# A change to a kernel

A Trainium2 kernel in raw Bass. Each change is traced through the code before it is run; then its result is given, and at the end why.

## The inputs

From the reference program:

~~~python
kernel_name = 'mk_rec_standalone_d1_rec_r8_704400'
_drawn_inputs = setup_inputs
def setup_inputs(seed: int=0):
    np.random.seed(seed)
    _w = jnp.asarray
    def _rec_inputs():
        import jax
        import jax.numpy as jnp
        _rk = jax.random.key(seed)
        r_inputs = -0.00103678 + 1.00048 * jax.random.normal(jax.random.fold_in(_rk, 1), (512, 40, 16), jnp.float32)
        return r_inputs
    r_inputs = _rec_inputs()
    def _L0_rec_setup():
        import jax, jax.numpy as jnp
        import numpy as np
        B, M, D = (256, 40, 16)
        UNITS = [100, 100, 100]
        W_SCALE = 0.05
        key = jax.random.key(seed)
        ks = jax.random.split(key, 6)
        inputs = jax.random.normal(ks[0], (B, M, D), dtype=jnp.float32)
        W0 = jax.random.normal(ks[1], (M, M, UNITS[0]), dtype=jnp.float32) * W_SCALE
        W1 = jax.random.normal(ks[2], (M, UNITS[0], UNITS[1]), dtype=jnp.float32) * W_SCALE
        W2 = jax.random.normal(ks[3], (M, UNITS[1], UNITS[2]), dtype=jnp.float32) * W_SCALE
        b0 = jnp.zeros((UNITS[0],), dtype=jnp.float32)
        b1 = jnp.zeros((UNITS[1],), dtype=jnp.float32)
        b2 = jnp.zeros((UNITS[2],), dtype=jnp.float32)
        lin_w = jax.random.normal(ks[4], (sum(UNITS), 1), dtype=jnp.float32) * W_SCALE
        lin_b = jnp.zeros((1,), dtype=jnp.float32)
        return {'inputs': inputs, 'W0': W0, 'W1': W1, 'W2': W2, 'b0': b0, 'b1': b1, 'b2': b2, 'lin_w': lin_w, 'lin_b': lin_b}
    _L0_rec_all = _L0_rec_setup()
    _L0_rec_in = {k: v for k, v in _L0_rec_all.items() if k in ('W0', 'W1', 'W2', 'b0', 'b1', 'b2', 'lin_w', 'lin_b')}
    del _L0_rec_all
    return {'r_inputs': r_inputs, 'L0_rec_W0': _L0_rec_in['W0'], 'L0_rec_W1': _L0_rec_in['W1'], 'L0_rec_W2': _L0_rec_in['W2'], 'L0_rec_b0': _L0_rec_in['b0'], 'L0_rec_b1': _L0_rec_in['b1'], 'L0_rec_b2': _L0_rec_in['b2'], 'L0_rec_lin_w': _L0_rec_in['lin_w'], 'L0_rec_lin_b': _L0_rec_in['lin_b']}
def setup_inputs(seed=0):
    import zlib
    import numpy as np
    out = dict(_drawn_inputs(seed))
    spreads = {'L0_rec_b0': (0.0, 0.1), 'L0_rec_b1': (0.0, 0.292), 'L0_rec_b2': (0.0, 0.294)}
    factors = {}
    for name, (base, spread) in spreads.items():
        noise = np.random.default_rng([zlib.crc32(name.encode()), seed]).standard_normal(out[name].shape)
        drawn = base * np.exp(spread * noise) if base else spread * noise
        out[name] = jnp.asarray(drawn.astype(out[name].dtype))
    for name, factor in factors.items():
        out[name] = (out[name] * factor).astype(out[name].dtype)
    return out
~~~

## The kernel

This version passes the check below.

~~~python
from contextlib import ExitStack
import concourse.bass as bass
from concourse import mybir
B, M, D = 512, 40, 16
H = 100
F = M + 1
J = H + 1
T = 3
C = (F // 2 + 1) // T
P = F + 1
K = T * P
U = D // 2
N = 2 * B
NCH = U * C
SLOTS = 2 * C
LAG = 8
BODY = 2 * C
PRODUCT_AT = 20
C1_AT = 3 * C - LAG
VP = 4
VK = M // VP
VW = 1024
QT = 32
CONST_ROW = M // 4
GI = 5
LOWER = F // 2 + 1
UPPER = F - LOWER
NG = 5
GW = 1024
LAST = (F - 2 * GI * (NG - 1)) * J
W1_CUTS = (0, 1, 2, 3, NG)
DR = 64
LEFT = 2 * (C - 1)
RIGHT = P + T - 1 + C - 1 - F
DW = LEFT + F + RIGHT
DS = 6
WC_CUTS = (0, 1, 3, C)
WQ_CUTS = (0, 2, C)
PREP_CUTS = (0, 2, 4, C)
PREP_AT = (10, 12)
GATHER_AT = 8
GATHER = [(side, t, piece) for piece in range(len(WQ_CUTS) - 1) for t in range(T) for side in range(2)]
LOW_AT = 64
SW = 128 + C - 1
WARM = 20
E_AT = 0
Z_AT = E_AT + DR
ROW_AT = Z_AT + 2 * QT - 1
HOT_AT = ROW_AT + J
B2_AT = HOT_AT + QT
LB_AT = B2_AT + 1
SEL_AT = LB_AT + 1
SMALL = SEL_AT + SW
def build(nc, xa, xw, w0_pairs, w1x, w2h, small, out):
    fp32, f32r = mybir.dt.float32, mybir.dt.float32r
    ALU, ACT = mybir.AluOpType, mybir.ActivationFunctionType
    with ExitStack() as ctx:
        def sb(name, shape, dt=fp32):
            return ctx.enter_context(nc.sbuf_tensor(name, shape, dt))
        def sem(name):
            return ctx.enter_context(nc.semaphore(name))
        z_high = sb("z_high", [128, SLOTS, N], f32r)
        z_low = sb("z_low", [128, SLOTS, N], f32r)
        xb_z = sb("xb_z", [128, C, N])
        x_a = sb("x_a", [128, 2, N])
        wc_high = sb("wc_high", [128, C * J], f32r)
        wc_low = sb("wc_low", [128, C * J], f32r)
        wq_high = sb("wq_high", [128, C * J], f32r)
        wq_low = sb("wq_low", [128, C * J], f32r)
        pair_sb = sb("pair_sb", [128, 2 * C * J])
        w2_d = sb("w2_d", [128, VP * VW])
        w1_post = sb("w1_post", [128, (NG - 1) * GW + LAST])
        small_sb = sb("small_sb", [128, SMALL])
        select_r = sb("select_r", [K, SW], f32r)
        v_rows = sb("v_rows", [128, J])
        v_sb = sb("v_sb", [J, DR])
        const_sb = sb("const_sb", [1, 1])
        ones = sb("ones", [J, 1])
        warm_sb = sb("warm_sb", [128, B], mybir.dt.bfloat16)
        acc = sb("acc", [J, N])
        out_sb = sb("out_sb", [1, B])
        spread = small_sb[:, E_AT:E_AT + DR]
        lw3 = small_sb[0:H, Z_AT + QT - 1:Z_AT + QT]
        lw2_row = small_sb[0:H, ROW_AT:ROW_AT + J]
        lw2_hot = small_sb[0:H, HOT_AT:HOT_AT + QT]
        b2 = small_sb[0:H, B2_AT:B2_AT + 1]
        linb = small_sb[0:1, LB_AT:LB_AT + 1]
        select_sb = small_sb[0:K, SEL_AT:SEL_AT + SW]
        w0_sides = pair_sb.ap().rearrange("p (c s j) -> p c s j", s=2, j=J)
        q_sides = pair_sb.ap().rearrange("p (s n) -> p s n", s=2)
        x_split = z_high[:, SLOTS - 1, :]
        c1_sb = [w1_post[0:J, i * N:(i + 1) * N] for i in range(2)]
        prod = w1_post[0:J, 2 * N:3 * N]
        c1_ps = [ctx.enter_context(nc.psum_tensor(f"c1_ps{i}", [128, N], fp32)) for i in range(2)]
        q_ps = [ctx.enter_context(nc.psum_tensor(f"q_ps{i}", [128, N], fp32)) for i in range(2)]
        sel_ps = (q_ps[0], c1_ps[1])
        warm_ps = q_ps[1][:, 0:B]
        v_ps = q_ps[1][:, 0:J]
        vt_ps = q_ps[1][0:J, B:B + DR]
        const_ps = q_ps[1][0:1, N - 1:N]
        d_ps = [q_ps[1][:, i * B:i * B + GI * J] for i in range(2)]
        out_ps = c1_ps[0][0:1, 0:B]
        d_dram = nc.dram_tensor("d_dram", [DR, DW * J], fp32, kind="Internal")
        xb_loaded = [sem(f"xb_loaded{c}") for c in range(C)]
        xa_loaded = [sem(f"xa_loaded{i}") for i in range(2)]
        w0_loaded = [sem(f"w0_loaded{i}") for i in range(len(WC_CUTS) - 1)]
        w1_loaded = [sem(f"w1_loaded{i}") for i in range(len(W1_CUTS) - 1)]
        w2_loaded = [sem(f"w2_loaded{i}") for i in range(VP)]
        small_loaded, selected = sem("small_loaded"), sem("selected")
        d_stored, d_stored_pool = sem("d_stored"), sem("d_stored_pool")
        dpair_loaded = [sem(f"dpair_loaded{i}") for i in range(len(WQ_CUTS) - 1)]
        out_stored = sem("out_stored")
        v_multiplied, v_rows_copied = sem("v_multiplied"), sem("v_rows_copied")
        v_turned, v_copied = sem("v_turned"), sem("v_copied")
        const_done = sem("const_done")
        const_copied, select_rounded = sem("const_copied"), sem("select_rounded")
        dgroup_done, dgroup_copied = sem("dgroup_done"), sem("dgroup_copied")
        dgroup_copied_dve = sem("dgroup_copied_dve")
        wc_sums, wc_highs, wc_ready = sem("wc_sums"), sem("wc_highs"), sem("wc_ready")
        wq_sums, wq_highs, wq_ready = sem("wq_sums"), sem("wq_highs"), sem("wq_ready")
        last_sums, last_highs, last_ready = sem("last_sums"), sem("last_highs"), sem("last_ready")
        filled, equals_cleared = sem("filled"), sem("equals_cleared")
        z_done, high_done, low_done = sem("z_done"), sem("high_done"), sem("low_done")
        c1_done, c1_psum_free, c1_copied = sem("c1_done"), sem("c1_psum_free"), sem("c1_copied")
        z_slots_free, q_psum_free = sem("z_slots_free"), sem("q_psum_free")
        xa_high, xa_split = sem("xa_high"), sem("xa_split")
        acc_done = sem("acc_done")
        last_q_done = sem("last_q_done")
        last_done, total_done, out_ready = sem("last_done"), sem("total_done"), sem("out_ready")
        block = ctx.enter_context(nc.Block())
        def gather_d(eng, side, t, piece):
            c0 = max(WQ_CUTS[piece], 1 if side == 1 and t == 0 else 0)
            c1 = WQ_CUTS[piece + 1]
            a, b = LEFT - (C - 1) * t, LEFT + t + c0
            row, column, c_step = (a, b, 1) if side == 0 else (b, a, DW)
            src = bass.AP(tensor=d_dram, offset=(row * DW + column) * J,
                          ap=[[(DW + 1) * J, P], [c_step * J, c1 - c0], [1, J]])
            eng.dma_start(q_sides[P * t:P * (t + 1), side, c0 * J:c1 * J].rearrange("p (c j) -> p c j", j=J), src
                         ).then_inc(dpair_loaded[piece], 16)
        def store_d(eng, upper, column, first, n, stored, rows=(0, DR)):
            r0, r1 = rows
            eng.dma_start(d_dram[r0:r1, column * J:(column + n) * J],
                         w2_d[DR * upper + r0:DR * upper + r1, first * J:(first + n) * J]).then_inc(stored, 16)
        def chunks(tile, c0, c1):
            return tile[0:K, c0 * J:c1 * J].rearrange("p (c j) -> p c j", j=J)
        @block.sync
        def _(sp):
            def load_xa(u, par):
                sp.dma_start(x_a[:, par, :], xa[:, bass.ds(u * N, N)]).then_inc(xa_loaded[par], 16)
            def load_xb(u, c):
                sp.dma_start(xb_z[:, c, :], xw[c:c + 128, bass.ds(u * N, N)]).then_inc(xb_loaded[c], 16)
            def load_w0(i):
                cols = slice(WC_CUTS[i] * 2 * J, WC_CUTS[i + 1] * 2 * J)
                sp.dma_start(pair_sb[:, cols], w0_pairs[:, cols]).then_inc(w0_loaded[i], 16)
            def load_w2(i):
                cols = slice(i * VW, (i + 1) * VW)
                sp.dma_start(w2_d[:, cols], w2h[:, cols]).then_inc(w2_loaded[i], 16)
            def load_w1(i):
                cols = slice(W1_CUTS[i] * GW, min(W1_CUTS[i + 1] * GW, (NG - 1) * GW + LAST))
                sp.dma_start(w1_post[:, cols], w1x[:, cols]).then_inc(w1_loaded[i], 16)
            load_xa(0, 0)
            load_xb(0, 0)
            load_w0(0)
            sp.dma_start(small_sb[:, :], small).then_inc(small_loaded, 16)
            for i in range(1, len(WC_CUTS) - 1):
                load_w0(i)
            for i in range(VP):
                load_w2(i)
            for i in range(len(W1_CUTS) - 1):
                load_w1(i)
            load_xa(1, 1)
            for c in range(2):
                sp.wait_ge(low_done, c + 1)
                load_xb(1, c)
            sp.wait_ge(dgroup_copied, 1)
            sp.wait_ge(dgroup_copied_dve, 1)
            store_d(sp, 0, LEFT, 0, 2 * GI, d_stored)
            store_d(sp, 1, LEFT + LOWER, 0, 2 * GI, d_stored)
            store_d(sp, 0, LEFT + F, 0, RIGHT, d_stored, (32, DR))
            sp.wait_ge(dgroup_copied, 2)
            sp.wait_ge(dgroup_copied_dve, 2)
            store_d(sp, 0, LEFT + 2 * GI, 2 * GI, 2 * GI, d_stored)
            store_d(sp, 1, LEFT + LOWER + 2 * GI, 2 * GI, 2 * GI, d_stored)
            sp.wait_ge(dgroup_copied, 3)
            store_d(sp, 0, LEFT + 4 * GI, 4 * GI, LOWER - 4 * GI, d_stored)
            sp.wait_ge(equals_cleared, 1)
            sp.wait_ge(d_stored, 16 * DS)
            sp.wait_ge(d_stored_pool, 16)
            for side, t, piece in GATHER:
                if piece == 1 and (side, t) == (0, 0):
                    sp.wait_ge(low_done, 3)
                    load_xb(1, 2)
                if side == 0 or piece > 0:
                    gather_d(sp, side, t, piece)
            for c in range(3, C):
                sp.wait_ge(low_done, c + 1)
                load_xb(1, c)
            with sp.Fori(0, U // 2 - 1) as it:
                for par in range(2):
                    u = it * 2 + (2 + par)
                    sp.wait_ge(z_done, (it * 2 + (1 + par)) * C)
                    load_xa(u, par)
                    for c in range(C):
                        sp.wait_ge(low_done, (it * 2 + (1 + par)) * C + (c + 1))
                        load_xb(u, c)
            sp.wait_ge(out_ready, 1)
            sp.dma_start(out, out_sb[:, :]).then_inc(out_stored, 16)
            sp.wait_ge(out_stored, 16)
        @block.vector
        def _(dve):
            def form(it, m):
                u, c = divmod(m, C)
                dve.wait_ge(xa_loaded[u % 2], it * 16 + 16 * (u // 2 + 1))
                if 0 < m < C:
                    dve.wait_ge(selected, m)
                    x_b = sel_ps[m % 2][0:K, :]
                else:
                    dve.wait_ge(xb_loaded[c], it * 32 + 16 * (u if c > 0 else u + 1))
                    x_b = xb_z[0:K, c, :]
                nc.vector.tensor_tensor(xb_z[0:K, c, :], x_a[0:K, u % 2, :], x_b, ALU.mult).then_inc(z_done, 1)
            def split(it, m):
                c = m % C
                dve.wait_ge(high_done, it * BODY + (m + 1))
                dve.wait_ge(z_slots_free, it * BODY + (m + 1))
                nc.vector.tensor_tensor(z_low[0:K, m % SLOTS, :], xb_z[0:K, c, :],
                                        z_high[0:K, m % SLOTS, :].bitcast(fp32), ALU.subtract).then_inc(low_done, 1)
            def product(it, u):
                dve.wait_ge(z_slots_free, it * BODY + (SLOTS + C * (u + 1)))
                dve.wait_ge(c1_copied, it * 2 + (u + 1))
                dve.wait_ge(acc_done, it * 2 + (u + 1))
                nc.vector.tensor_tensor(prod, q_ps[u % 2][0:J, :], c1_sb[u % 2], ALU.mult).then_inc(q_psum_free, 1)
                dve.wait_ge(q_psum_free, it * 2 + (u + 3))
                nc.vector.tensor_tensor(acc[:, :], acc[:, :], prod, ALU.add).then_inc(acc_done, 1)
            def last_product(cols):
                nc.vector.tensor_tensor(prod[:, cols], q_ps[1][0:J, cols], c1_sb[1][:, cols],
                                        ALU.mult).then_inc(last_done, 1)
            def split_x():
                dve.wait_ge(xa_high, 1)
                nc.vector.tensor_tensor(x_split[LOW_AT:K], x_a[LOW_AT:K, 0, :], x_split[LOW_AT:K].bitcast(fp32),
                                        ALU.subtract).then_inc(xa_split, 1)
            def copy_d(g):
                dve.wait_ge(dgroup_done, g + 1)
                nc.vector.tensor_copy(w2_d[:, g * GI * J:(g + 1) * GI * J], d_ps[g % 2]).then_inc(dgroup_copied_dve, 1)
            def first_weights(i):
                cols = slice(PREP_CUTS[i] * J, PREP_CUTS[i + 1] * J)
                dve.wait_ge(dpair_loaded[i], 16 * sum(g[2] == i for g in GATHER))
                nc.vector.tensor_tensor(q_sides[0:K, 0, cols], q_sides[0:K, 0, cols], q_sides[0:K, 1, cols],
                                        ALU.add).then_inc(wq_sums, 1)
                dve.wait_ge(wq_sums, i + 1)
                nc.vector.tensor_copy(wq_high[0:K, cols], q_sides[0:K, 0, cols]).then_inc(wq_highs, 1)
                dve.wait_ge(wq_highs, i + 1)
                nc.vector.tensor_tensor(wq_low[0:K, cols], q_sides[0:K, 0, cols], wq_high[0:K, cols].bitcast(fp32),
                                        ALU.subtract).then_inc(wq_ready, 1)
            def products(it, m0):
                for m in range(m0, m0 + BODY):
                    if m == 5:
                        copy_d(1)
                    form(it, m)
                    if m == 5:
                        copy_d(3)
                    if m == 0:
                        split_x()
                        split(it, 0)
                    if m >= PRODUCT_AT and (m - PRODUCT_AT) % C == 0:
                        product(it, (m - PRODUCT_AT) // C)
                    if m > 1:
                        split(it, m - 1)
                    if m in PREP_AT:
                        first_weights(PREP_AT.index(m))
            products(0, 0)
            with dve.Fori(0, NCH // BODY - 1) as it:
                products(it, BODY)
            split(0, NCH - 1)
            product(0, U - 2)
            dve.wait_ge(acc_done, U)
            nc.vector.tensor_tensor(acc[:, 0:B], acc[:, 0:B], acc[:, B:N], ALU.add).then_inc(acc_done, 1)
            dve.wait_ge(c1_copied, U)
            dve.wait_ge(last_q_done, 1)
            last_product(slice(0, B))
            dve.wait_ge(last_done, 1)
            dve.wait_ge(acc_done, U + 1)
            nc.vector.tensor_tensor(acc[:, 0:B], acc[:, 0:B], prod[:, 0:B], ALU.add).then_inc(acc_done, 1)
            dve.wait_ge(last_q_done, 2)
            last_product(slice(B, B + B // 2))
            last_product(slice(B + B // 2, N))
        @block.scalar
        def _(act):
            def round_high(it, m):
                act.wait_ge(z_done, it * BODY + (m + 1))
                act.wait_ge(z_slots_free, it * BODY + (m + 1))
                nc.scalar.activation(z_high[0:K, m % SLOTS, :], xb_z[0:K, m % C, :], ACT.Copy).then_inc(high_done, 1)
            def copy_c1(it, u):
                act.wait_ge(c1_done, it * 2 + (u + 1))
                if u >= 1:
                    act.wait_ge(q_psum_free, it * 2 + (u + 1))
                nc.scalar.activation(c1_sb[u % 2], c1_ps[u % 2][0:J, :], ACT.Copy).then_inc(c1_copied, 1)
                act.wait_ge(c1_copied, it * 2 + (u + 1))
                act.sem_inc(c1_psum_free, 1)
            def copy_d(g):
                rows, n = (2 * DR, GI * J) if g < NG - 1 else (DR, J)
                act.wait_ge(dgroup_done, g + 1)
                nc.scalar.activation(w2_d[0:rows, g * GI * J:g * GI * J + n], d_ps[g % 2][0:rows, 0:n],
                                     ACT.Copy).then_inc(dgroup_copied, 1)
            act.wait_ge(xa_loaded[0], 16)
            nc.scalar.activation(x_split[0:K], x_a[0:K, 0, :], ACT.Copy).then_inc(xa_high, 1)
            round_high(0, 0)
            act.wait_ge(small_loaded, 16)
            nc.scalar.activation(select_r[:, :], select_sb, ACT.Copy).then_inc(select_rounded, 1)
            for i in range(len(WC_CUTS) - 1):
                act.wait_ge(wc_sums, i + 1)
                nc.scalar.activation(chunks(wc_high, WC_CUTS[i], WC_CUTS[i + 1]),
                                     w0_sides[0:K, WC_CUTS[i]:WC_CUTS[i + 1], 0, :], ACT.Copy).then_inc(wc_highs, 1)
            round_high(0, 1)
            round_high(0, 2)
            act.wait_ge(v_multiplied, 1)
            nc.scalar.activation(v_rows[:, :], v_ps, ACT.Copy).then_inc(v_rows_copied, 1)
            act.wait_ge(const_done, 1)
            act.wait_ge(v_turned, 1)
            nc.scalar.activation(v_sb[:, :], vt_ps, ACT.Copy).then_inc(v_copied, 1)
            nc.scalar.activation(const_sb[:, :], const_ps, ACT.Identity, bias=linb,
                                 scale=float(D)).then_inc(const_copied, 1)
            round_high(0, 3)
            copy_d(0)
            round_high(0, 4)
            copy_d(2)
            copy_d(4)
            act.wait_ge(dgroup_copied, 3)
            act.wait_ge(dgroup_copied_dve, 2)
            for m in range(5, BODY):
                if m == GATHER_AT:
                    act.wait_ge(equals_cleared, 1)
                    act.wait_ge(d_stored, 16 * DS)
                    act.wait_ge(d_stored_pool, 16)
                    for t in range(T):
                        gather_d(act, 1, t, 0)
                if m == C:
                    act.wait_ge(z_done, C)
                    act.sem_inc(q_psum_free, 2)
                    act.sem_inc(c1_psum_free, 2)
                if m == C1_AT:
                    copy_c1(0, 0)
                round_high(0, m)
            with act.Fori(0, NCH // BODY - 1) as it:
                for m in range(BODY, 2 * BODY):
                    if (m - C1_AT) % C == 0:
                        copy_c1(it, (m - C1_AT) // C)
                    round_high(it, m)
            copy_c1(0, U - 1)
            act.wait_ge(total_done, 1)
            nc.scalar.activation(out_sb[:, :], out_ps, ACT.Identity, bias=const_sb[0:1, 0:1]).then_inc(out_ready, 1)
        @block.gpsimd
        def _(pool):
            nc.gpsimd.memset(ones[:, :], 1.0)
            nc.gpsimd.memset(warm_sb[:, :], 0.0).then_inc(filled, 1)
            nc.gpsimd.memset(acc[:, :], 0.0).then_inc(acc_done, 1)
            nc.gpsimd.sem_inc(z_slots_free, SLOTS)
            for i in range(len(WC_CUTS)):
                if i < len(WC_CUTS) - 1:
                    side = w0_sides[0:K, WC_CUTS[i]:WC_CUTS[i + 1], :, :]
                    pool.wait_ge(w0_loaded[i], 16)
                    nc.gpsimd.tensor_tensor(side[:, :, 0, :], side[:, :, 0, :], side[:, :, 1, :],
                                            ALU.add).then_inc(wc_sums, 1)
                if i > 0:
                    c0, c1 = WC_CUTS[i - 1], WC_CUTS[i]
                    pool.wait_ge(wc_highs, i)
                    nc.gpsimd.tensor_tensor(chunks(wc_low, c0, c1), w0_sides[0:K, c0:c1, 0, :],
                                            chunks(wc_high, c0, c1).bitcast(fp32), ALU.subtract).then_inc(wc_ready, 1)
            pool.wait_ge(wc_ready, len(WC_CUTS) - 1)
            nc.gpsimd.memset(q_sides[0:P, 1, 0:J], 0.0).then_inc(equals_cleared, 1)
            pool.wait_ge(equals_cleared, 1)
            pool.wait_ge(dgroup_copied, 2)
            pool.wait_ge(dgroup_copied_dve, 2)
            store_d(pool, 1, 0, UPPER - LEFT, LEFT, d_stored_pool, (0, 32))
            cols = slice(PREP_CUTS[2] * J, PREP_CUTS[3] * J)
            pool.wait_ge(dpair_loaded[1], 16 * sum(g[2] == 1 for g in GATHER))
            nc.gpsimd.tensor_tensor(q_sides[0:K, 0, cols], q_sides[0:K, 0, cols], q_sides[0:K, 1, cols],
                                    ALU.add).then_inc(last_sums, 1)
            pool.wait_ge(last_sums, 1)
            nc.gpsimd.tensor_copy(wq_high[0:K, cols], q_sides[0:K, 0, cols]).then_inc(last_highs, 1)
            pool.wait_ge(last_highs, 1)
            nc.gpsimd.tensor_tensor(wq_low[0:K, cols], q_sides[0:K, 0, cols], wq_high[0:K, cols].bitcast(fp32),
                                    ALU.subtract).then_inc(last_ready, 1)
        @block.tensor
        def _(pe):
            def chunk_products(ps, high, low, m):
                c, slot = m % C, m % SLOTS
                for k, (w, z) in enumerate(((high, z_high), (low, z_high), (high, z_low))):
                    for h in range(2):
                        last = nc.tensor.matmul(ps[0:J, h * B:(h + 1) * B], w[0:K, c * J:(c + 1) * J],
                                                z[0:K, slot, h * B:(h + 1) * B],
                                                start=(c == 0 and k == 0), stop=(c == C - 1 and k == 2))
                return last
            def last_q(m, cols):
                c, slot = m % C, m % SLOTS
                for k, (w, z) in enumerate(((wq_high, z_high), (wq_low, z_high), (wq_high, z_low))):
                    last = nc.tensor.matmul(q_ps[1][0:J, cols], w[0:K, c * J:(c + 1) * J], z[0:K, slot, cols],
                                            start=False, stop=(c == C - 1 and k == 2))
                return last
            def c1_chunk(it, m):
                u, c = divmod(m, C)
                if m in WC_CUTS[:-1]:
                    pe.wait_ge(wc_ready, WC_CUTS.index(m) + 1)
                pe.wait_ge(high_done, it * BODY + (m + 1))
                pe.wait_ge(low_done, it * BODY + (m + 1))
                if c == 0 and u >= 1:
                    pe.wait_ge(c1_psum_free, it * 2 + (u + 1))
                last = chunk_products(c1_ps[u % 2], wc_high, wc_low, m)
                if c == C - 1:
                    last.then_inc(c1_done, 1)
            def q_chunk(it, m):
                u, c = divmod(m, C)
                if m in PREP_CUTS[:2]:
                    pe.wait_ge(wq_ready, PREP_CUTS.index(m) + 1)
                if m == PREP_CUTS[2]:
                    pe.wait_ge(last_ready, 1)
                if c == 0:
                    pe.wait_ge(q_psum_free, it * 2 + (u + 1))
                chunk_products(q_ps[u % 2], wq_high, wq_low, m).then_inc(z_slots_free, 1)
            def select_xb(m):
                if m == 1:
                    pe.wait_ge(select_rounded, 1)
                    pe.wait_ge(xa_split, 1)
                if m > 2:
                    pe.wait_ge(z_done, m - 1)
                for h in range(2):
                    cols = slice(h * B, (h + 1) * B)
                    last = nc.tensor.matmul(sel_ps[m % 2][:, cols], select_r[:, m:m + 128], x_split[0:K, cols],
                                            start=True, stop=True)
                last.then_inc(selected, 1)
            def constant():
                nc.tensor.matmul(const_ps, lw3, b2, start=True, stop=True).then_inc(const_done, 1)
            def warm():
                nc.tensor.matmul(warm_ps, warm_sb[:, 0:128], warm_sb[:, :], start=True, stop=True)
            def v_piece(i):
                if i == 0:
                    nc.tensor.matmul(v_ps[0:QT, :], lw2_hot, lw2_row, start=True, stop=False)
                pe.wait_ge(w2_loaded[i], 16)
                first = i * (VW - VK * J)
                for k in range(i * VK, (i + 1) * VK):
                    n, tile = divmod(k, 4)
                    last = nc.tensor.matmul(v_ps[QT * tile:QT * (tile + 1), :],
                                            small_sb[0:H, Z_AT + QT - 1 - n:Z_AT + 2 * QT - 1 - n],
                                            w2_d[0:H, first + k * J:first + (k + 1) * J],
                                            start=(n == 0 and tile > 0), stop=(n == M // 4 - 1))
                if i == VP - 1:
                    last.then_inc(v_multiplied, 1)
            def turn_v():
                pe.wait_ge(v_rows_copied, 1)
                nc.tensor.matmul(vt_ps, v_rows[:, :], spread, start=True, stop=True).then_inc(v_turned, 1)
            def d_group(g):
                if g == 0:
                    pe.wait_ge(v_copied, 1)
                if g == 1:
                    pe.wait_ge(const_copied, 1)
                if g in W1_CUTS:
                    pe.wait_ge(w1_loaded[W1_CUTS.index(g)], 16)
                if g in (2, 4):
                    pe.wait_ge(dgroup_copied, g // 2)
                if g == 3:
                    pe.wait_ge(dgroup_copied_dve, 1)
                n = (GI if g < NG - 1 else 1) * J
                first = g * GW
                last = nc.tensor.matmul(d_ps[g % 2][0:DR, 0:n], v_sb[:, :], w1_post[0:J, first:first + n],
                                        start=True, stop=True)
                if g < NG - 1:
                    last = nc.tensor.matmul(d_ps[g % 2][DR:2 * DR, 0:n], v_sb[:, :],
                                            w1_post[0:J, first + n:first + 2 * n], start=True, stop=True)
                last.then_inc(dgroup_done, 1)
            pe.wait_ge(filled, 1)
            for _ in range(WARM):
                warm()
            select_xb(1)
            select_xb(2)
            v_piece(0)
            c1_chunk(0, 0)
            select_xb(3)
            v_piece(1)
            select_xb(4)
            v_piece(2)
            v_piece(3)
            constant()
            select_xb(5)
            turn_v()
            d_group(0)
            d_group(1)
            select_xb(6)
            d_group(2)
            d_group(3)
            d_group(4)
            for m in range(1, LAG):
                c1_chunk(0, m)
            whole = (NCH - LAG) // BODY
            with pe.Fori(0, whole) as it:
                for m in range(LAG, LAG + BODY):
                    q_chunk(it, m - LAG)
                    c1_chunk(it, m)
            for m in range(LAG + whole * BODY, NCH):
                q_chunk(0, m - LAG)
                c1_chunk(0, m)
            for m in range(NCH - LAG, NCH - 2):
                q_chunk(0, m)
            for h in range(2):
                last_q(NCH - 2, slice(h * B, (h + 1) * B))
                last_q(NCH - 1, slice(h * B, (h + 1) * B)).then_inc(last_q_done, 1)
            pe.wait_ge(acc_done, U + 2)
            pe.wait_ge(c1_psum_free, U + 2)
            nc.tensor.matmul(out_ps, ones[:, :], acc[:, 0:B], start=True, stop=False)
            for i in range(2):
                pe.wait_ge(last_done, i + 2)
                last = nc.tensor.matmul(out_ps[:, i * B // 2:(i + 1) * B // 2], ones[:, :],
                                        prod[:, B + i * B // 2:B + (i + 1) * B // 2], start=False, stop=(i == 1))
            last.then_inc(total_done, 1)
def kernel(r_inputs, L0_rec_W0, L0_rec_W1, L0_rec_W2, L0_rec_b0, L0_rec_b1, L0_rec_b2, L0_rec_lin_w, L0_rec_lin_b):
    import numpy as np
    import concourse.bacc as bacc
    from concourse.bass_utils import run_bass_kernel_spmd
    x, w0, w1, w2, b0, b1, b2, lw, lb = (np.asarray(a) for a in (
        r_inputs, L0_rec_W0, L0_rec_W1, L0_rec_W2, L0_rec_b0, L0_rec_b1, L0_rec_b2, L0_rec_lin_w, L0_rec_lin_b))
    f = x.dtype
    xt = np.ones((F, D * B), f)
    xt[:M] = x.transpose(1, 2, 0).reshape(M, D * B)
    r = np.arange(K)
    t, p = r // P, r % P
    real = p < F
    a = (p - (C - 1) * t) % F
    xa = np.zeros((128, D * B), f)
    xa[:K][real] = xt[a[real]]
    xw = np.ascontiguousarray(xt[np.arange(SW) % F])
    full = np.zeros((F, F, J), f)
    full[:M, :M, :H] = w0
    full[M, M, :H] = b0
    full[M, M, H] = 1
    w0_pairs = np.zeros((128, C, 2, J), f)
    for c in range(C):
        b = (r + c) % F
        w0_pairs[:K, c, 0] = full[a, b]
        w0_pairs[:K, c, 1] = full[b, a]
    w0_pairs[:P, 0, 1] = 0
    w0_pairs[:K][~real] = 0
    w1f = np.zeros((128, F, J), f)
    w1f[:H, :M, :H] = w1.transpose(2, 0, 1)
    w1f[:H, M, H] = b1
    w1f[H, M, :H] = lw[:H, 0]
    w1x = np.zeros((128, (NG - 1) * GW + LAST), f)
    for g in range(NG):
        groups = [np.arange(g * GI, min((g + 1) * GI, LOWER)), np.arange(LOWER + g * GI, min(LOWER + (g + 1) * GI, F))]
        part = w1f[:, np.concatenate(groups)].reshape(128, -1)
        w1x[:, g * GW:g * GW + part.shape[1]] = part
    w2h = np.zeros((128, VP, VW), f)
    w2j = np.zeros((H, M, J), f)
    w2j[:, :, :H] = w2.transpose(2, 0, 1)
    w2h[:H, :, :VK * J] = w2j.reshape(H, VP, VK * J)
    small = np.zeros((128, SMALL), f)
    feature = (np.arange(DR) - LEFT) % F
    home = np.where(feature < M, QT * (feature % 4) + feature // 4, CONST_ROW)
    small[home, E_AT + np.arange(DR)] = 1
    small[:H, Z_AT + QT - 1] = lw[2 * H:, 0]
    small[0, ROW_AT:ROW_AT + H] = lw[H:2 * H, 0]
    small[0, ROW_AT + H] = 1
    small[0, HOT_AT + CONST_ROW] = 1
    small[:H, B2_AT] = b2
    small[0, LB_AT] = lb[0]
    for first in (0, 2 * P):
        small[first:first + F, SEL_AT:] = a[first:first + F, None] == np.arange(SW) % F
    arrays = {
        "xa": xa, "xw": xw, "w0_pairs": w0_pairs.reshape(128, 2 * C * J), "w1x": w1x,
        "w2h": w2h.reshape(128, VP * VW), "small": small,
    }
    nc = bacc.Bacc("TRN2", target_bir_lowering=False, num_devices=1)
    args = {n: nc.dram_tensor(n, v.shape, mybir.dt.from_np(v.dtype), kind="ExternalInput").ap()
            for n, v in arrays.items()}
    out = nc.dram_tensor("out", (1, B), mybir.dt.float32, kind="ExternalOutput").ap()
    build(nc, out=out, **args)
    r = run_bass_kernel_spmd(nc, [arrays], core_ids=[0])
    return r.results[0]["out"].reshape(B, 1)
~~~

## The check

Each version is built for the chip and then run in the instruction-level simulator with its race detector on. The run must end, and the outputs must be finite and agree with the reference within bounds. A version can fail by a data race, a semaphore race, a deadlock, NaN or inf, wrong values, a read of memory that it has not written, or a refusal by the build. The simulator fills memory that was never written with NaN and refuses most reads of bytes that still belong to an earlier tile. The race detector takes semaphore waits and drains, with what follows from them, as order. Queue order serves between TensorE's matmuls and transposes, except in the row-tile case below; on another engine it does not order a compute instruction's write after an earlier compute instruction's read, whatever the distance. It also counts as data races, when nothing orders them, two engines on one PSUM bank and 32-partition quadrant, reads included; two matmuls from different row tiles of one tiling mode into one bank and quadrant; and two Pool instructions in which different Q7 cores both read or both write the same 16 partitions, the cores being counted from each operand's start partition. A wait on an engine's compute instruction covers its earlier compute instructions. Most reads of SBUF or PSUM bytes last written under another tensor's name are refused, padding included.

## Change 1, to the kernel above

~~~diff
--- before.py
+++ after.py
@@ -13,7 +13,7 @@
 N = 2 * B
 NCH = U * C
 SLOTS = 2 * C
-LAG = 8
+LAG = 7
 BODY = 2 * C
 PRODUCT_AT = 20
 C1_AT = 3 * C - LAG
@@ -37,8 +37,8 @@
 WC_CUTS = (0, 1, 3, C)
 WQ_CUTS = (0, 2, C)
 PREP_CUTS = (0, 2, 4, C)
-PREP_AT = (10, 12)
-GATHER_AT = 8
+PREP_AT = (7, 9)
+GATHER_AT = 7
 GATHER = [(side, t, piece) for piece in range(len(WQ_CUTS) - 1) for t in range(T) for side in range(2)]
 LOW_AT = 64
 SW = 128 + C - 1
@@ -169,9 +169,6 @@
             for i in range(len(W1_CUTS) - 1):
                 load_w1(i)
             load_xa(1, 1)
-            for c in range(2):
-                sp.wait_ge(low_done, c + 1)
-                load_xb(1, c)
             sp.wait_ge(dgroup_copied, 1)
             sp.wait_ge(dgroup_copied_dve, 1)
             store_d(sp, 0, LEFT, 0, 2 * GI, d_stored)
@@ -188,11 +185,14 @@
             sp.wait_ge(d_stored_pool, 16)
             for side, t, piece in GATHER:
                 if piece == 1 and (side, t) == (0, 0):
-                    sp.wait_ge(low_done, 3)
-                    load_xb(1, 2)
+                    sp.wait_ge(low_done, 1)
+                    load_xb(1, 0)
+                if piece == 1 and (side, t) == (1, 1):
+                    sp.wait_ge(low_done, 2)
+                    load_xb(1, 1)
                 if side == 0 or piece > 0:
                     gather_d(sp, side, t, piece)
-            for c in range(3, C):
+            for c in range(2, C):
                 sp.wait_ge(low_done, c + 1)
                 load_xb(1, c)
             with sp.Fori(0, U // 2 - 1) as it:
@@ -255,6 +255,8 @@
                 for m in range(m0, m0 + BODY):
                     if m == 5:
                         copy_d(1)
+                    if m == C:
+                        split(it, C - 1)
                     form(it, m)
                     if m == 5:
                         copy_d(3)
@@ -263,10 +265,13 @@
                         split(it, 0)
                     if m >= PRODUCT_AT and (m - PRODUCT_AT) % C == 0:
                         product(it, (m - PRODUCT_AT) // C)
-                    if m > 1:
+                    if m == PREP_AT[0]:
+                        first_weights(0)
+                        split(it, C)
+                    elif m > 1 and m != C + 1:
                         split(it, m - 1)
-                    if m in PREP_AT:
-                        first_weights(PREP_AT.index(m))
+                    if m == PREP_AT[1]:
+                        first_weights(1)
             products(0, 0)
             with dve.Fori(0, NCH // BODY - 1) as it:
                 products(it, BODY)
~~~

### Trace

1. The diff, hunk by hunk.
 - `LAG` 8→7. This moves `C1_AT = 3 * C - LAG`, PE's prologue `range(1, LAG)`, the loop `range(LAG, LAG + BODY)` and PE's tail.
 - `PREP_AT` (10,12)→(7,9) and `GATHER_AT` 8→7: places of DVE's `first_weights` and ACT's side-1 gathers.
 - SP: early `load_xb(1, 0)` and `load_xb(1, 1)` removed (`xb_z`, `xb_loaded`, `low_done`).
 - SP: those two loads placed among the piece-1 gathers; `load_xb(1, 2)` goes to the trailing loop, now `range(2, C)`.
 - DVE: `split(it, C - 1)` before `form` at m == C.
 - DVE: `first_weights(0)` then `split(it, C)` at m == 7, none at m == 8, `first_weights(1)` at m == 9.

2. Constants: F = 41, J = 101, C = 7, P = 42, K = 126, U = 8, NCH = 56, BODY = 14, SLOTS = 14. With LAG = 7, `C1_AT` = 14 (it was 13), and `whole` = 49 // 14 = 3. PE's loop runs c1 chunks 7..48 and q chunks 0..41, its tail c1 49..55 with q 42..48, then q 49..53, then the two `last_q` pairs for 54 and 55. Every chunk is covered once.

3. Split coverage on DVE. In `products(0, 0)`: m=0 splits 0, m=2..6 split 1..5, m=7 splits 6 before `form` and 7 after `first_weights(0)`, m=8 splits nothing, m=9 splits 8, up to m=13 splitting 12. In the loop m runs 14..27, so the tests for 7, 8 and 9 never hold and 13..26 are split. Order and count of `low_done` hold.

4. Could the moved loads stall the front? SP reaches piece 1 after `equals_cleared`, `d_stored` and `d_stored_pool`. Those need `copy_d(1)` and `copy_d(3)` at DVE m=5, before anything at m=7. `form(7)` waits `xb_loaded[0]` ≥ 32, and SP's `low_done` ≥ 1 is met by split 0. `form(8)` waits `xb_loaded[1]` ≥ 16 and SP needs `low_done` ≥ 2, met by split 1. No cycle. Each load overwrites `xb_z[:, c]` only after the split of that chunk, which itself follows `high_done`, so both earlier readers are covered.

5. Does `first_weights(0)` at m=7 wait on something held behind it? It needs `dpair_loaded[0]` ≥ 96: three gathers from SP, three from ACT at m == 7. ACT gets there after `round_high(0, 6)`, which needs `z_done` 7, and `form(6)` precedes on DVE. After its gathers ACT waits `z_done` ≥ 7 and adds 2 to `q_psum_free` and `c1_psum_free`. PE's `q_chunk(0)` then waits `wq_ready` 1 and `q_psum_free` 1, and `c1_chunk(7)` needs `low_done` 8, the split after `first_weights(0)`. All arrive. `q_ps[0]`, the bank of the even selections, is free because `z_done` 7 covers the forms reading it. `first_weights(1)` at m=9 waits six piece-1 gathers, all SP's, which wait on splits 0 and 1 only.

6. `C1_AT` on ACT. Prologue: `for m in range(5, BODY)` runs 5..13 and tests `if m == C1_AT`, that is m == 14. Never true, so `copy_c1(0, 0)` is not issued there. Loop: `for m in range(BODY, 2 * BODY)` runs 14..27 with `(m - C1_AT) % C == 0`, true at m=14 (argument 0) and m=21 (argument 1). The loop has 56 // 14 − 1 = 3 trips.

7. Which units get copied? Trip 0: units 0 and 1. Trip 1: 2 and 3. Trip 2: 4 and 5. After the loop, `copy_c1(0, U - 1)` takes unit 7. Unit 6 is copied nowhere. With the old value 13 the sequence was 0, then 1 and 2, 3 and 4, 5 and 6, then 7.

8. Side question: `if u >= 1` now skips the `q_psum_free` wait for real units 2 and 4, since the Python argument is 0. Is overwriting `c1_sb[0]` ordered after its product? Unit 2's copy comes at chunk 28, after `round_high` of chunk 27 waited `z_done` ≥ 28. DVE issued product 0 at m=20, before `form(27)`, and by the check's rule a wait on an engine's compute instruction covers its earlier compute instructions. Unit 4's copy at chunk 42 follows product 2 at 34 likewise. Ordered.

9. Does anything stop earlier? Product 0 at m=20 needs `c1_copied` ≥ 1: ACT's copy at m=14 needs `c1_done` 1, from `c1_chunk(6)`. `c1_chunk(14)` needs `c1_psum_free` 3, that is 2 plus that copy. Middle: product 2 at chunk 34 needs `c1_copied` 3, given at chunk 28. Late: `c1_chunk(49)`, unit 7, needs `c1_psum_free` 8 = 2 + copies 0..5, met. Product 5 at chunk 55 needs `c1_copied` 6, met. `q_chunk(49)` needs `q_psum_free` 8 = 2 + products 0..5, met.

10. The tail. ACT enters `copy_c1(0, 7)`: `c1_done` ≥ 8 is reached by `c1_chunk(55)`, and `q_psum_free` ≥ 8 is met. The activation writes `c1_sb[1]` and raises `c1_copied` from 6 to 7. Then ACT executes `act.wait_ge(c1_copied, it * 2 + (u + 1))` with 0 + 8 = 8. The only incrementer of `c1_copied` is this activation, and seven were issued in all. The wait cannot be met.

11. The others: DVE's `product(0, 6)` waits `c1_copied` ≥ 7, passes, and multiplies by unit 4's leftover in `c1_sb[0]`, wrong but finite. DVE then does `dve.wait_ge(c1_copied, U)`, 8, and stops. PE finishes `last_q` and waits `acc_done` ≥ U + 2 = 10, beyond what DVE has given, and then `c1_psum_free` 10. SP waits `out_ready`. The Trainium skill's page on debugging hangs names an unsatisfiable semaphore wait as a usual cause; this is one.

12. Weighing: the reordered prologue closes on data order and semaphore counts. The stale unit 6 would give wrong values, but no output is ever stored. The shortfall of `c1_copied` at 7 against a wait for 8 holds on every schedule, so the run should stop with ACT, DVE, PE and SP all waiting.

Verdict before the run: it deadlocks (chance of passing: 2 in 100).

### Result

The version deadlocked.

~~~text
DeadlockException: Deadlock detected!
simulate(): machine quiescent with 5 timeline(s) still parked — deadlock:
  The program has branches, so an instruction said to be still to come may never run.
  Core 0: DVE is stuck at I-512 (EventSemaphore, just before kernel.py:235): c1_copied (Sem153) is 7 and must be >= 8. Everything found on this core that adds to it has run; ACT I-693 (Activation, kernel.py:301) is the last in program order.
  Core 0: ACT is stuck at I-695 (EventSemaphore, just before kernel.py:355): c1_copied (Sem153) is 7 and must be >= 8. Everything found on this core that adds to it has run; ACT I-693 (Activation, kernel.py:301) is the last in program order.
  Core 0: PL is stuck at I-1306 (EventSemaphore, just after kernel.py:386): barrier_Pool_Activation_PE_DVE_SP_gather (Sem96) is 0 and must be >= 4. SP I-1303 (Drain, just after kernel.py:207) would add 1, but comes 2 instructions after I-240, where SP is stuck; 3 more instructions would add to it.
  Core 0: SP is stuck at I-240 (DMACopy, kernel.py:207): out_ready (Sem162) is 0 and must be >= 1. ACT I-697 (Activation, kernel.py:355) would add 1, but comes 1 instruction after I-695, where ACT is stuck.
  Core 0: PE is stuck at I-1286 (EventSemaphore, just before kernel.py:512): acc_done (Sem158) is 9 and must be >= 10. DVE I-516 (TensorTensor, kernel.py:287) would add 1, but comes 3 instructions after I-512, where DVE is stuck.
~~~

## Trying a fix

Steps 6, 7 and 10 found this. With `C1_AT` at 14 the prologue issues no `copy_c1`, so the loop's six copies and the final one leave `c1_copied` at 7, where ACT and DVE each need 8. A repair must supply the missing copy in unit order; placing `C1_AT` at 13 restores unit 0's.

~~~diff
--- before.py
+++ after.py
@@ -17,5 +17,5 @@
 BODY = 2 * C
 PRODUCT_AT = 20
-C1_AT = 3 * C - LAG
+C1_AT = 2 * C - 1
 VP = 4
 VK = M // VP
~~~

At 13, ACT copies unit 0 in the prologue, units 1 to 6 in three trips and unit 7 afterwards: eight copies, so `c1_copied` reaches 8 and `c1_psum_free` 10. Unit 0's copy needs only `c1_chunk(6)`, which PE issues before its loop. Unit 2's copy at 27 waits for product 0, issued at 20. The remaining risk is a race in the moved loads and first weights; their waits appear to cover it. Chance of passing: 89 in 100.

The patched version passed the check.

The run confirms the forecast: the build, the semaphore counts, the race detector and the values all pass, though the patched version was not run on a chip. The patch cures the fault and keeps every hunk of the change. It gives up the tie between `C1_AT` and `LAG`. Leaving 14 and adding `copy_c1(0, U - 2)` after ACT's loop would also make eight copies; no run tested that.

## Why change 1 failed

The deciding rule is that a wait for more than the sum of all increments can never pass; it comes from the code's counts and the message. Before the change `LAG` = 8 gave `C1_AT` = 13, the last value that `range(5, BODY)` reaches, so the prologue issued the copy that the loop's count relies on. A chip would hang too: the Trainium skill's page on debugging hangs lists an unsatisfiable set of semaphore waits as a cause (not run).

The trace in hindsight. The verdict before the run was right. Steps 6, 7 and 10 decided it, and DVE, ACT, PE and SP were parked as steps 10 and 11 said. The second effect named in step 11, `product(0, 6)` using unit 4's leftover, has the same cause and is absent from the patched version, where unit 6 is copied at m = 27 of the last trip. That version kept the moved loads and splits and passed, so under the check the doubts of steps 4 and 5 are settled. Step 8's ordering of units 2 and 4 without the `q_psum_free` wait was not tested by it: there those units are copied with u = 2 and do wait.

To carry over. When a pipeline lag changes, recompute every constant derived from it and check that the peeled prologue, loop and tail together still issue the step once per unit. Then compare the total increments of its semaphore with the largest wait.
